# A change to a kernel

A Trainium2 kernel in raw Bass. Each change is traced through the code before it is run; then its result is given, and at the end why.

## The inputs

From the reference program:

~~~python
kernel_name = 'mk_decoder_preln_d1_seqx_r8_6cd3f8'
~~~

The reference program's inputs, by name, type and shape:

~~~text
x: float32 [8, 128, 256]
ctx_2048: float32 [8, 128, 256]
L0_attn_Wq: float32 [256, 256]
L0_attn_bq: float32 [256]
L0_attn_Wk: float32 [256, 64]
L0_attn_bk: float32 [64]
L0_attn_Wv: float32 [256, 64]
L0_attn_bv: float32 [64]
L0_attn_Wo: float32 [256, 256]
L0_attn_bo: float32 [256]
L0_ffn_gate_w: float32 [16, 256]
L0_ffn_sgate_w: float32 [1, 256]
L0_ffn_w13: float32 [16, 352, 256]
L0_ffn_w2: float32 [16, 256, 176]
L0_ffn_shared_gate_up_w: float32 [1408, 256]
L0_ffn_shared_down_w: float32 [256, 704]
~~~

## The kernel

This version passes the check below. Parts that the changes do not touch are left out, as marked.

~~~python
from contextlib import ExitStack
import numpy as np
import concourse.bass as bass
from concourse import mybir
F32 = mybir.dt.float32
F32R = mybir.dt.float32r
BF16 = mybir.dt.bfloat16
U32 = mybir.dt.uint32
U16 = mybir.dt.uint16
I32 = mybir.dt.int32
ALU = mybir.AluOpType
ACT = mybir.ActivationFunctionType
AX = mybir.AxisListType
B, T, D = 8, 128, 256
NH, DH, NG = 16, 16, 4
PAD = 32
BLK = 4
TILES = 4
STK = 64
KC = D // 128
QKV = NH * DH + 2 * NG * DH
ROT = NH * DH + NG * DH
TOPK = 4
NE, HE, HS = 16, 176, 704
SC = -(-HS // 128)
NCO = NE + 1
NG2 = NCO + 1
HALF = 512
NHALF = B * T // HALF
HB = B // NHALF
WROW = KC * 256 + D
GU = 2 * HE
REGION = B * T
ROWS = 64
NBLK = -(-((B * T * TOPK + NE * (ROWS - 1)) // ROWS) // 2)
RW = 3
RB = 4
PACK = 6
WORDS = -(-NBLK // PACK)
NEXP = WORDS * PACK
EMPTY = NE * REGION
PICKS = B * T * TOPK
YROW = PICKS + NBLK * 128
UNPLACED = float(2 ** 16)
XW = D + 2 * TOPK
NZERO = 3
LOT = 4
SCALE = DH ** -0.5
EPS = 1e-5
MASKED = -1e30
LATER = (slice(2, 4), slice(4, B))
WARM = (13, 3, 22, 3)
def decoder_layer(nc, x_in, ctx_in, ctxt_in, wqkv_in, bqkv_in, wo_in, bo_in, rope_in, masks_in, gate_in,
                  w13_in, w2_in, shared_in, ident_in, iota_in, tri_in, upto_in, picks_in, dump_in, packs_in, out):
    ctx = ExitStack()
    with ctx:
        def sb(name, shape, dt=F32):
            return ctx.enter_context(nc.sbuf_tensor(name, shape, dt))
        def bank(name, dt=F32):
            return ctx.enter_context(nc.psum_tensor(name, [128, 2048 // mybir.dt.size(dt)], dt))
        def sem(name):
            return ctx.enter_context(nc.semaphore(name))
        base = -(-nc.sbuf_base // 32) * 32
        cursor = [base]
        def place(name, shape, dt=F32):
            n = 1
            for extent in shape[1:]:
                n *= extent
            at = cursor[0]
            cursor[0] = at + -(-n * mybir.dt.size(dt) // 32) * 32
            return nc.alloc_sbuf_tensor_at(name, shape, dt, offset=at)
# ... lines 72 to 119 left out
        after = place("after", [NE, 2, 2 * NEXP])
# ... lines 121 to 188 left out
        cursor[0] = cross_at
        xb = place("xb", [128, RB, XW])
        w2 = place("w2", [128, NE, KC, D])
        xbt = place("xbt", [128, 2, KC, 128])
        sg = place("sg", [128, 2, HE])
        hb = place("hb", [128, 2, D])
        hbt = place("hbt", [128, 2, KC, 128])
        yb = place("yb", [128, RB, D])
        cursor[0] = max(cursor[0], after_cross)
        sb("slab", [128, (cursor[0] - base) // 4])
        x_slots = nc.dram_tensor("x_slots", [EMPTY + 128, XW], F32)
        y_picks = nc.dram_tensor("y_picks", [YROW, D], F32)
        keys_d = nc.dram_tensor("keys_d", [B, 2, 3, DH, 2 * BLK * 128], F32)
# ... lines 202 to 207 left out
        LOTS = (slice(0, LOT), slice(LOT, B - 1), slice(B - 1, B))
        LOGITS_AT, RANKS_AT, COUNTS_AT, TABLE_AT = (0, 0, 256), (128, 128, 296), 0, 16
        ps_r = [ps_x, ps_w, ps_w]
        def logits_of(i):
            n = LOTS[i].stop - LOTS[i].start
            return ps_r[i][:, LOGITS_AT[i]:LOGITS_AT[i] + NG2 * n].rearrange("p (b e) -> p b e", e=NG2)
        def ranks_of(i):
            n = LOTS[i].stop - LOTS[i].start
            return ps_r[i][:, RANKS_AT[i]:RANKS_AT[i] + NE * n].rearrange("p (b e) -> p b e", e=NE)
# ... lines 217 to 314 left out
        rows_added = sem("rows_added")
        xb_loaded = [sem(f"xb_loaded{r}") for r in range(RB)]
        w2_loaded = sem("w2_loaded")
        w2_odd_loaded = [sem(f"w2_odd_loaded{r}") for r in range(RW)]
        w13_odd_ready = sem("w13_odd_ready")
        yb_placed = [sem(f"yb_placed{r}") for r in range(RB)]
        hb_padded = sem("hb_padded")
        xbt_psum = sem("xbt_psum")
# ... lines 323 to 334 left out
        SELF, CROSS = 0, 1
        @block.sync
        def _(sp):
# ... lines 338 to 350 left out
            def store_keys(part, source):
                for half in range(2):
                    sp.dma_start(keys_d[:, half, part, :, :].rearrange("c d (q m) -> (d q) c m", q=BLK),
                                 source[64 * half:64 * half + 64, :, :].bitcast(F32)).then_inc(keys_stored, 16)
            def load_keys(c):
                if c:
                    sp.wait_ge(scores_psum[CROSS], 4 * c)
                for half in range(2):
                    sp.dma_start(ktc[STK * half:STK * half + 3 * DH, :, :, :].bitcast(F32).rearrange("p u j n -> p (u j n)"),
                                 keys_d[c, half].rearrange("s d m -> (s d) m")).then_inc(ktc_loaded, 16)
# ... lines 361 to 385 left out
            def load_down(n):
                if n >= RW:
                    sp.wait_ge(yb_psum, n - RW + 1)
                e = sp.value_load(table[0:1, n:n + 1], min_val=0, max_val=NE - 1)
                sp.dma_start(w2_odd[:, n % RW, :, :].rearrange("p k d -> p (k d)"),
                             w2_in[:, bass.ds(e, 1), :, :].rearrange("p e k d -> p (e k d)")).then_inc(w2_odd_loaded[n % RW], 16)
# ... lines 392 to 396 left out
            for n in range(NBLK):
                load_down(n)
            for r in range(RB):
                sp.wait_ge(yb_placed[r], 16 * len(range(r, NBLK, RB)))
            for b in range(B):
                sp.dma_start(yg[:, b, :, :], y_picks[T * TOPK * b:T * TOPK * (b + 1), :].rearrange("(p k) d -> p k d", k=TOPK)
# ... lines 403 to 408 left out
        def _(pool):
# ... lines 410 to 445 left out
            def inverse_deviation(kind, b):
                pool.wait_ge(ve_ready[kind], b + 1)
                pool.tensor_tensor(rstd2[:, kind:kind + 1], ve2[:, kind:kind + 1], expo[:, 0:1], ALU.pow
                                   ).then_inc(rstd_ready[kind], 1)
            def pad_context(c):
                if not isinstance(c, int) or c:
                    pool.wait_ge(values_psum[CROSS], 2 * c)
                pool.tensor_copy(c_pad[:, :, :, 0:DH],
                                 ctx_sb[:, bass.ds(c, 1), :].rearrange("p b (j g d) -> p (b j) g d", j=BLK, g=TILES)
                                 ).then_inc(c_pad_ready, 1)
            def split_shared(c):
                pool.wait_ge(sw_loaded, 16 * c + 16)
                pool.tensor_copy(sw_h[:, bass.ds(c, 1), :].rearrange("p c n -> p (c n)"), sw_raw[:, :]).then_inc(swh_ready, 1)
                pool.wait_ge(swh_ready, c + 1)
                pool.tensor_tensor(sw_l[:, bass.ds(c, 1), :].rearrange("p c n -> p (c n)"), sw_raw[:, :],
                                   sw_h[:, bass.ds(c, 1), :].rearrange("p c n -> p (c n)").bitcast(F32), ALU.subtract
                                   ).then_inc(swl_ready, 1)
            def keep_rows(b):
                pool.wait_ge(xn3_ready, b + 1)
                pool.tensor_copy(x[:, bass.ds(b, 1), 0:D].rearrange("p b d -> p (b d)"), xn3[:, :]).then_inc(xn3_kept, 1)
            def scatter(b):
                for k in range(TOPK):
                    pool.indirect_dma_start(x_slots[:, :], bass.IndirectOffsetOnAxis(slots[:, TOPK * b + k:TOPK * b + k + 1], 0),
                                            x[:, b, :], None).then_inc(scattered, 16)
            def iteration(t, cross_on, tail_on):
                if cross_on:
                    pad_context(t - 1)
                turn(t + 1)
                if tail_on:
                    inverse_deviation(CROSS, t - 2)
                    keep_rows(t - 2)
                    pool.wait_ge(qk_low, 2 * t + 4)
                    split_shared(t - 2)
                else:
                    pool.wait_ge(var1_ready, 2 + t)
                    pool.tensor_tensor(rstd1[:, LATER[t]], ve1[:, LATER[t]], expo[:, LATER[t]], ALU.pow
                                       ).then_inc(rstd1_ready, 1)
                inverse_deviation(SELF, t)
            iteration(0, False, False)
            iteration(1, True, False)
            with pool.Fori(2, B - 1) as t:
                iteration(t, True, True)
            pad_context(B - 2)
            pool.wait_ge(rows_zeroed, 16 * (NE + 1))
            pool.wait_ge(gate_loaded, 96)
            pool.wait_ge(xn3_kept, LOT)
            pool.wait_ge(slots_ready, 1)
            scatter(0)
            inverse_deviation(CROSS, B - 3)
            keep_rows(B - 3)
            split_shared(SC - 1)
            inverse_deviation(SELF, B - 1)
            scatter(1)
            pad_context(B - 1)
            inverse_deviation(CROSS, B - 2)
            keep_rows(B - 2)
            scatter(2)
            scatter(3)
            pool.wait_ge(xn3_kept, B - 1)
            pool.wait_ge(slots_ready, 2)
            scatter(4)
            inverse_deviation(CROSS, B - 1)
            keep_rows(B - 1)
            scatter(5)
            scatter(6)
            pool.wait_ge(xn3_kept, B)
            pool.wait_ge(slots_ready, 3)
            scatter(7)
            def place_rows(n):
                pool.wait_ge(yb_ready, n + 1)
                pool.wait_ge(ids_ready, n + 1)
                pool.indirect_dma_start(y_picks[:, :], bass.IndirectOffsetOnAxis(ids[:, n:n + 1], 0),
                                        yb[:, n % RB, :], None).then_inc(yb_placed[n % RB], 16)
            def gather_rows(n):
                if n >= RB:
                    pool.wait_ge(xbt_psum, n - RB + 1)
                    pool.wait_ge(ids_ready, n - RB + 1)
                pool.indirect_dma_start(xb[:, n % RB, :], None, x_slots[:, :],
                                        bass.IndirectOffsetOnAxis(rows[:, n:n + 1], 0)).then_inc(xb_loaded[n % RB], 16)
            pool.wait_ge(x3_ready, B)
            pool.wait_ge(table_ready, 1)
            pool.wait_ge(scattered, 16 * TOPK * B)
            for n in range(RB):
                gather_rows(n)
            for n in range(NBLK):
                if n + RB < NBLK:
                    gather_rows(n + RB)
                if n:
                    place_rows(n - 1)
            place_rows(NBLK - 1)
        @block.scalar
        def _(act):
            act.dma_start(ident[:, :], ident_in).then_inc(ident_loaded, 16)
            act.dma_start(bqkv[:, :], bqkv_in.partition_broadcast(128)).then_inc(rope_loaded, 16)
            act.dma_start(masks[:, :, :].bitcast(U16), masks_in).then_inc(masks_loaded, 16)
            act.dma_start(bo[:, :], bo_in.partition_broadcast(128)).then_inc(wo_loaded, 16)
            act.dma_start(wo[:, :, :], wo_in.rearrange("(k p) n -> p k n", p=128)).then_inc(wo_loaded, 16)
            def front_a(f):
                act.wait_ge(xt1_psum, f + 1)
                act.activation(xt1[:, :, :], ps_w[:, 0:KC * 128].rearrange("p (k n) -> p k n", k=KC), ACT.Copy
                               ).then_inc(xt1_ready, 1)
            def front_c(f, u):
                act.wait_ge(q_psum, 2 * f + u + 1)
                act.activation(qt[:, u, :, :], ps_q[:, :].rearrange("p (j n) -> p j n", j=BLK), ACT.Copy, scale=SCALE
                               ).then_inc(qt_ready, 1)
            def cross_q(c, u):
                act.wait_ge(qc_psum, 2 * c + u + 1)
                act.activation(qtc[:, u, :, :], ps_q[:, :].rearrange("p (j n) -> p j n", j=BLK), ACT.Copy, scale=SCALE
                               ).then_inc(qtc_ready, 1)
            def exps(kind, b, g):
                act.wait_ge(max_ready[kind], 4 * b + g + 1)
                for j in range(BLK):
                    ins = act.activation(probs[:, g, j, :], ps_s[g][:, 128 * j:128 * j + 128], ACT.Exp,
                                         bias=neg_max[:, g, j:j + 1])
                ins.then_inc(probs_ready[kind], 1)
            def take_probs_t(kind, b, g):
                act.wait_ge(probs_t_psum[kind], 4 * b + g + 1)
                act.activation(probs_t[:, g, :, :], ps_s[g].rearrange("p (j n) -> p j n", j=BLK), ACT.Copy
                               ).then_inc(probs_t_ready[kind][g // 2], 1)
            def take_values(kind, b):
                act.wait_ge(values_psum[kind], 2 * b + 2)
                act.activation((values_t if kind == SELF else values_tc)[:, :, :],
                               ps_o[:, :].rearrange("p (j n) -> p j n", j=BLK), ACT.Copy).then_inc(values_taken[kind], 1)
            def take_attn_t(b):
                act.wait_ge(attn_t_psum, b + 1)
                act.activation(attn_t[:, :, :], ps_x[:, 0:KC * 128].rearrange("p (k n) -> p k n", k=KC), ACT.Copy
                               ).then_inc(attn_t_ready, 1)
            def take_xth(b, source):
                act.wait_ge(xt3_psum, b + 1)
                act.activation(xth[:, :, bass.ds(b * T, T)],
                               source[:, 0:KC * 128].rearrange("p (k n) -> p k n", k=KC), ACT.Copy
                               ).then_inc(xth_ready, 1)
            def route_exps(i):
                bs = LOTS[i]
                act.wait_ge(shifted_ready, i + 1)
                act.activation(ex[:, bs, :], ex[:, bs, :], ACT.Exp).then_inc(exps_ready, 1)
                act.activation(ex_g[:, bs], logits_of(i)[:, :, NE], ACT.Exp, scale=-1.0).then_inc(exps_ready, 1)
            def iteration(t, cross_on, tail_on, lot=None):
                last = isinstance(t, int) and t == B - 1
                if tail_on:
                    take_values(CROSS, t - 2)
                if not last:
                    front_a(t + 1)
                for g in range(TILES):
                    exps(SELF, t, g)
                if lot is not None:
                    route_exps(lot)
                if cross_on:
                    cross_q(t - 1, 0)
                take_probs_t(SELF, t, 2)
                take_probs_t(SELF, t, 3)
                if cross_on:
                    cross_q(t - 1, 1)
                    exps(CROSS, t - 1, 0)
                take_values(SELF, t)
                if cross_on:
                    exps(CROSS, t - 1, 1)
                if tail_on:
                    take_xth(t - 2, ps_x)
                if cross_on:
                    exps(CROSS, t - 1, 2)
                    exps(CROSS, t - 1, 3)
                take_attn_t(t)
                if cross_on:
# ... lines 610 to 625 left out
            def gate(n):
                act.wait_ge(up_psum, 2 * n + 1)
                if n >= 2:
                    act.wait_ge(hid_ready, n - 1)
                act.activation(silu[:, n % 2, :], ps_g[n % 2][:, :], ACT.Silu).then_inc(silu_ready, 1)
            def high_hidden(n):
                act.wait_ge(hid_ready, n + 1)
                if n >= 2:
                    act.wait_ge(down_done, n - 1)
                act.activation(hid_h[:, n % 2, :], hid[:, n % 2, :], ACT.Copy).then_inc(hidh_ready, 1)
            def take_y(half):
                act.wait_ge(down_done, (half + 1) * SC)
                act.activation(y_t[:, 0, :], ps_y[0][:, :], ACT.Copy).then_inc(yt_ready, 1)
            take_values(CROSS, B - 2)
            for u in range(2):
                cross_q(B - 1, u)
            exps(CROSS, B - 1, 0)
            exps(CROSS, B - 1, 1)
            take_xth(B - 2, ps_x)
            exps(CROSS, B - 1, 2)
            exps(CROSS, B - 1, 3)
            route_exps(1)
            take_probs_t(CROSS, B - 1, 1)
            take_probs_t(CROSS, B - 1, 2)
            gate(0)
            take_values(CROSS, B - 1)
            high_hidden(0)
            gate(1)
            high_hidden(1)
            take_xth(B - 1, ps_w)
            gate(2)
            high_hidden(2)
            gate(3)
            route_exps(2)
            for n in range(3, SC):
                high_hidden(n)
                if n + 1 < SC:
                    gate(n + 1)
            take_y(0)
            def take_rows_t(n):
                act.wait_ge(xbt_psum, n + 1)
                if n >= 2:
                    act.wait_ge(gu_psum, n - 1)
                act.activation(xbt[:, n % 2, :, :], ps_xt[n % 2][:, 0:KC * 128].rearrange("p (k n) -> p k n", k=KC),
                               ACT.Copy).then_inc(xbt_ready, 1)
            def block_gate(n):
                act.wait_ge(gu_psum, n + 1)
                if n >= 2:
                    act.wait_ge(hb_ready, n - 1)
                act.activation(sg[:, n % 2, :], ps_gu[n % 2][:, 0:HE], ACT.Silu).then_inc(sg_ready, 1)
            def take_hidden_t(n):
                act.wait_ge(hbt_psum, n + 1)
                if n >= 2:
                    act.wait_ge(yb_psum, n - 1)
                act.activation(hbt[:, n % 2, :, :], ps_ht[n % 2][:, 0:KC * 128].rearrange("p (k n) -> p k n", k=KC),
                               ACT.Copy).then_inc(hbt_ready, 1)
            act.wait_ge(table_ready, 2)
            packed = [act.value_load(words[0:1, WORDS + i:WORDS + i + 1], min_val=0, max_val=NE ** PACK - 1) for i in range(WORDS)]
            number = act.alloc_register("expert_odd")
            def copy_up(n):
                act.reg_alu(number, packed[n // PACK], 4 * (n % PACK), ALU.logical_shift_right)
                act.reg_alu(number, number, NE - 1, ALU.bitwise_and)
                e = act.snap(number, min_val=0, max_val=NE - 1)
                if n >= 2:
                    act.wait_ge(gu_psum, n - 1)
                act.activation(w13_odd[:, n % 2, :, :], w13[:, bass.ds(e, 1), :, :].rearrange("p e k n -> p (e k) n"), ACT.Copy
                               ).then_inc(w13_odd_ready, 1)
            act.wait_ge(w13_loaded, 64)
            act.wait_ge(x2_ready, B)
            copy_up(0)
            copy_up(1)
            take_rows_t(0)
            take_rows_t(1)
            block_gate(0)
            copy_up(2)
            for n in range(NBLK):
                if n + 1 < NBLK:
                    block_gate(n + 1)
                take_hidden_t(n)
                if n + 2 < NBLK:
                    take_rows_t(n + 2)
                if n + 3 < NBLK:
                    copy_up(n + 3)
            gate(SC)
            for n in range(SC, 2 * SC):
                high_hidden(n)
                if n + 1 < 2 * SC:
                    gate(n + 1)
            take_y(1)
        @block.vector
        def _(dve):
            def one(ap, i):
                return ap[:, bass.ds(i, 1), :].rearrange("p b d -> p (b d)")
            links = [0]
            def link(ins):
                links[0] += 1
                ins.then_inc(chain1, 1)
                dve.wait_ge(chain1, links[0])
            def first_norms(bs):
                done = bs.start
                for b in range(bs.start, bs.stop):
                    dve.bn_stats(stat1[:, b, :], x[:, b, 0:D]).then_inc(stats1_ready, 1)
                for b in range(bs.start, bs.stop):
                    dve.wait_ge(stats1_ready, done + b + 1)
                    dve.bn_aggr(mv1[:, b, :], stat1[:, b, :]).then_inc(stats1_ready, 1)
                dve.wait_ge(stats1_ready, 2 * bs.stop)
                dve.tensor_scalar(ve1[:, bs], mv1[:, bs, 1], EPS, None, ALU.add).then_inc(var1_ready, 1)
            def front_n(f):
                if not isinstance(f, int) or f:
                    dve.wait_ge(xt1_psum, f)
                dve.tensor_scalar(xn1[:, :], one(x[:, :, 0:D], f), mv1[:, bass.ds(f, 1), 0], rstd1[:, bass.ds(f, 1)], ALU.subtract, ALU.mult).then_inc(xn1_ready, 1)
            def front_r(f):
                dve.wait_ge(qkv_psum, f + 1)
                dve.tensor_tensor(qkv[:, :], ps_w[:, 0:QKV], bqkv[:, :], ALU.add).then_inc(qkv_ready, 1)
            def stacks():
                nq = NH * DH
                return (qk[:, 0:nq].rearrange("p (h d) -> p h d", h=NH), qk[:, nq:ROT].rearrange("p (h d) -> p h d", h=NG),
                        q_stk[:, :, :].rearrange("p h (s d) -> p h s d", d=DH),
                        k_stk[:, :, :].rearrange("p h (s d) -> p h s d", d=DH))
            def front_p(f):
                queries, keys, q_parts, k_parts = stacks()
                dve.wait_ge(qk_ready, f + 1)
                dve.tensor_copy(q_parts[:, :, 0:2, :], queries.unsqueeze(2).broadcast_to([128, NH, 2, DH])
                                ).then_inc(qk_high, 1)
                dve.tensor_copy(k_parts[:, :, 0:3:2, :], keys.unsqueeze(2).broadcast_to([128, NG, 2, DH])
                                ).then_inc(qk_high, 1)
            def front_l(f):
                queries, keys, q_parts, k_parts = stacks()
                dve.wait_ge(qk_high, 2 * f + 2)
                dve.tensor_tensor(q_parts[:, :, 2, :], queries, q_parts[:, :, 0, :].bitcast(F32), ALU.subtract
                                  ).then_inc(qk_low, 1)
                dve.tensor_tensor(k_parts[:, :, 1, :], keys, k_parts[:, :, 0, :].bitcast(F32), ALU.subtract
                                  ).then_inc(qk_low, 1)
            def front_v(f):
                if not isinstance(f, int) or f:
                    dve.wait_ge(values_psum[SELF], 2 * f)
                dve.tensor_copy(v_pad[:, :, 0:DH], qkv[:, ROT:QKV].rearrange("p (g d) -> p g d", g=NG)
                                ).then_inc(v_ready, 1)
            def front_k(f):
                dve.wait_ge(k_psum, f + 1)
                dve.tensor_copy(kt[:, :, :], ps_w[:, 0:256].rearrange("p (u n) -> p u n", u=2)).then_inc(kt_ready, 1)
            def row_max(kind, b, g):
                dve.wait_ge(scores_psum[kind], 4 * b + g + 1)
                dve.tensor_reduce(neg_max[:, g, :], ps_s[g].rearrange("p (j n) -> p j n", j=BLK), AX.X, ALU.max,
                                  negate=True).then_inc(max_ready[kind], 1)
            def take_probs_t(kind, b, g):
                dve.wait_ge(probs_t_psum[kind], 4 * b + g + 1)
                dve.tensor_copy(probs_t[:, g, :, :], ps_s[g].rearrange("p (j n) -> p j n", j=BLK)
                                ).then_inc(probs_t_ready[kind][g // 2], 1)
            def normalise(kind, b, inverse, result):
                dve.wait_ge(rows_psum[kind], b + 1)
                heads = ps_o[:, :].rearrange("p (h c) -> p h c", h=NH)
                dve.reciprocal(inverse[:, :], heads[:, :, DH]).then_inc(inv_ready[kind], 1)
                dve.wait_ge(inv_ready[kind], b + 1)
                if kind == SELF:
                    heads = heads.rearrange("p (j g) c -> p j g c", j=BLK)
                    dve.tensor_tensor(result[:, :].rearrange("p (g j d) -> p j g d", g=NG, j=BLK), heads[:, :, :, 0:DH],
                                      inverse[:, :].rearrange("p (j g) -> p j g", j=BLK).unsqueeze(3).broadcast_to([128, BLK, NG, DH]),
# ... lines 784 to 788 left out
            def carry_wait(i):
                dve.memset(spare[:, i:i + 1], 0.0)
# ... lines 791 to 801 left out
            def cross_rows(b):
                normalise(CROSS, b, inv_c, attn_c)
                dve.wait_ge(attn_ready[CROSS], b + 1)
                dve.tensor_tensor(one(x2, b), attn_c[:, :], one(x2, b), ALU.add).then_inc(x3_ready, 1)
            def third_norm(b):
                dve.wait_ge(rstd_ready[CROSS], b + 1)
                dve.tensor_scalar(xn3[:, :], one(x2, b), mv2[:, CROSS, 0:1], rstd2[:, CROSS:CROSS + 1],
                                  ALU.subtract, ALU.mult).then_inc(xn3_ready, 1)
            def second_norm(b):
                dve.wait_ge(rstd_ready[SELF], b + 1)
                dve.tensor_scalar(xn2[:, :], one(x2, b), mv2[:, SELF, 0:1], rstd2[:, SELF:SELF + 1],
                                  ALU.subtract, ALU.mult).then_inc(xn2_ready, 1)
            def stack_queries(b):
                queries = xn2[:, :].rearrange("p (h d) -> p h d", h=NH)
                parts = qc_stk[:, :, :].rearrange("p h (s d) -> p h s d", d=DH)
                dve.wait_ge(xn2_ready, b + 1)
                dve.tensor_copy(parts[:, :, 0:3:2, :], queries.unsqueeze(2).broadcast_to([128, NH, 2, DH])
                                ).then_inc(xn2_high, 1)
                dve.wait_ge(xn2_high, b + 1)
                dve.tensor_tensor(parts[:, :, 1, :], queries, parts[:, :, 0, :].bitcast(F32), ALU.subtract
                                  ).then_inc(xn2_low, 1)
            def take_xtl(b, source):
                dve.wait_ge(xth_ready, b + 1)
                cols = bass.ds(b * T, T)
                dve.tensor_tensor(xtl[:, :, cols], source[:, 0:KC * 128].rearrange("p (k n) -> p k n", k=KC),
                                  xth[:, :, cols].bitcast(F32), ALU.subtract).then_inc(xtl_ready, 1)
            def over(ap, n):
                return ap.unsqueeze(2).broadcast_to([128, ap.shape[1], n])
            def route_shift(i):
                bs = LOTS[i]
                dve.wait_ge(logits_psum, i + 1)
                link(dve.tensor_reduce(top_l[:, bs], logits_of(i)[:, :, 0:NE], AX.X, ALU.max))
                dve.tensor_tensor(ex[:, bs, :], logits_of(i)[:, :, 0:NE], over(top_l[:, bs], NE), ALU.subtract
                                  ).then_inc(shifted_ready, 1)
# ... lines 836 to 852 left out
            def route_pick(i):
                bs = LOTS[i]
                nb = bs.stop - bs.start
                dve.tensor_tensor(coef[:, bs, :], top_v[:, bs, 0:TOPK], over(ex_inv[:, bs], TOPK), ALU.mult).then_inc(chain1, 1)
                links[0] += 1
                link(dve.tensor_tensor(picked[:, 0:nb, :, :], iota[:, :].unsqueeze(1).unsqueeze(1).broadcast_to([128, nb, TOPK, NE]),
                                       top_f[:, bs, 0:TOPK].unsqueeze(3).broadcast_to([128, nb, TOPK, NE]), ALU.is_equal))
                dve.tensor_reduce(mask[:, bs, :], picked[:, 0:nb, :, :].rearrange("p b k e -> p b e k"), AX.X, ALU.max
                                  ).then_inc(mask_ready, 1)
# ... lines 862 to 872 left out
            def iteration(t, cross_on, tail_on, lot=None):
                last = isinstance(t, int) and t == B - 1
                if cross_on:
                    second_norm(t - 1)
# ... lines 877 to 925 left out
                statistics(SELF, t)
                if isinstance(t, int) and t < B - 2:
                    dve.wait_ge(rstd1_ready, 2)
                if not isinstance(t, int) or t < B - 2:
# ... lines 930 to 959 left out
            def block_counts():
                dve.wait_ge(gate_loaded, 96)
                dve.wait_ge(counts_psum, 1)
                link(dve.tensor_scalar(counts_i[:, 0:1], ps_t[0:NE, COUNTS_AT:COUNTS_AT + 1], float(ROWS - 1), None, ALU.add))
                link(dve.tensor_scalar(counts_i[:, 1:2], counts_i[:, 0:1], 6, None, ALU.arith_shift_right))
                link(dve.tensor_copy(counts[:, 0:1], counts_i[:, 1:2]))
                dve.tensor_scalar(counts[:, 1:2], counts[:, 0:1], -float(ROWS), float(REGION), ALU.mult, ALU.add
                                  ).then_inc(counts_ready, 1)
            def blocks_after():
                dve.wait_ge(ends_psum, 1)
                numbers = upto[:, NE + 128:NE + 128 + 2 * NEXP]
                ends = ps_t[0:NE, COUNTS_AT + 2:COUNTS_AT + 3]
                dve.tensor_scalar(after[:, 0, :], numbers, ends, None, ALU.is_ge).then_inc(after_ready, 1)
                dve.tensor_scalar(after[:, 1, :], numbers, ends, counts[:, 1:2], ALU.is_ge, ALU.mult).then_inc(after_ready, 1)
# ... lines 974 to 988 left out
            def gated(n):
                dve.wait_ge(silu_ready, n + 1)
                dve.wait_ge(up_psum, 2 * n + 2)
                if n >= 2:
                    dve.wait_ge(hidh_ready, n - 1)
                    dve.wait_ge(hidl_ready, n - 1)
                dve.tensor_tensor(hid[:, n % 2, :], silu[:, n % 2, :], ps_u[n % 2][:, :], ALU.mult).then_inc(hid_ready, 1)
            def low_hidden(n):
                dve.wait_ge(hidh_ready, n + 1)
                dve.tensor_tensor(hid_l[:, n % 2, :], hid[:, n % 2, :], hid_h[:, n % 2, :].bitcast(F32), ALU.subtract
                                  ).then_inc(hidl_ready, 1)
            def finish(half):
                dve.wait_ge(down_done, (half + 1) * SC)
                dve.tensor_copy(y_t[:, 1, :], ps_y[1][:, :]).then_inc(yt_ready, 1)
            def add_shared(half, pair):
                m = 2 * half + pair
                dve.wait_ge(rows_turned, m + 1)
                for i in range(2):
                    b = 2 * m + i
                    ins = dve.scalar_tensor_tensor(x2[:, b, :], ps_rows[pair][:, D * i:D * i + D], sig[:, b:b + 1], x2[:, b, :],
                                                   ALU.mult, ALU.add)
                    ins.then_inc(rows_added, 1)
            second_norm(B - 1)
            stack_queries(B - 1)
            cross_rows(B - 2)
            statistics(CROSS, B - 2)
            third_norm(B - 2)
            row_max(CROSS, B - 1, 0)
            row_max(CROSS, B - 1, 1)
            take_xtl(B - 2, ps_x)
            row_max(CROSS, B - 1, 2)
            row_max(CROSS, B - 1, 3)
            route_shift(1)
            take_probs_t(CROSS, B - 1, 0)
            take_probs_t(CROSS, B - 1, 3)
            route_top(1)
            route_pick(1)
            gated(0)
            route_slots(1)
            cross_rows(B - 1)
            statistics(CROSS, B - 1)
            low_hidden(0)
            third_norm(B - 1)
            gated(1)
            low_hidden(1)
            take_xtl(B - 1, ps_w)
            gated(2)
            low_hidden(2)
            gated(3)
            route_shift(2)
            low_hidden(3)
            route_top(2)
            route_pick(2)
            gated(4)
            route_slots(2)
            low_hidden(4)
            block_counts()
            gated(5)
            blocks_after()
            low_hidden(5)
            block_table()
            dve.wait_ge(x3_ready, B)
            dve.memset(hb[:, :, HE:D], 0.0).then_inc(hb_padded, 1)
            finish(0)
            for pair in range(2):
                add_shared(0, pair)
            def block_hidden(n):
                dve.wait_ge(sg_ready, n + 1)
                if n >= 2:
                    dve.wait_ge(hbt_psum, n - 1)
                dve.tensor_tensor(hb[:, n % 2, 0:HE], sg[:, n % 2, :], ps_gu[n % 2][:, HE:GU], ALU.mult).then_inc(hb_ready, 1)
            def take_block(n):
                dve.wait_ge(yb_psum, n + 1)
                if n >= RB:
                    dve.wait_ge(yb_placed[n % RB], 16 * (n // RB))
                dve.tensor_copy(yb[:, n % RB, :], ps_yb[n % 2][:, 0:D]).then_inc(yb_ready, 1)
            def block_ids(n):
                dve.wait_ge(xb_loaded[n % RB], 16 * (n // RB + 1))
                link(dve.scalar_tensor_tensor(found[:, n % 2, :], xb[:, n % RB, D:D + TOPK], of_block[:, n:n + 1],
                                              xb[:, n % RB, D + TOPK:XW], ALU.is_equal, ALU.mult))
                link(dve.tensor_reduce(offset[:, n % 2:n % 2 + 1], found[:, n % 2, :], AX.X, ALU.add))
                dve.scalar_tensor_tensor(ids[:, n:n + 1], offset[:, n % 2:n % 2 + 1], UNPLACED, dump[:, n:n + 1], ALU.add, ALU.min
                                         ).then_inc(ids_ready, 1)
            dve.wait_ge(table_ready, 4)
            block_hidden(0)
            block_ids(0)
            for n in range(NBLK):
                if n + 1 < NBLK:
                    block_hidden(n + 1)
                if n + 1 < NBLK:
                    block_ids(n + 1)
                if n >= 1:
                    take_block(n - 1)
            take_block(NBLK - 1)
            def combine(first, last):
                for b, k in (divmod(i, TOPK) for i in range(first, last)):
                    if k == 0:
                        dve.wait_ge(gathered[b], 16)
                    ins = dve.scalar_tensor_tensor(x2[:, b, :], yg[:, b, k, :], coef[:, b, k:k + 1], x2[:, b, :],
                                                   ALU.mult, ALU.add)
                    if k == TOPK - 1 and b < HB:
                        ins.then_inc(x_out_ready, 1)
                    else:
                        link(ins)
            dve.wait_ge(rows_added, HB)
            gated(SC)
            for n in range(SC, 2 * SC):
                low_hidden(n)
                if n + 1 < 2 * SC:
                    gated(n + 1)
                combine(6 * (n - SC), min(6 * (n - SC) + 6, B * TOPK))
            finish(1)
            for pair in range(2):
                m = 2 + pair
                dve.wait_ge(rows_turned, m + 1)
                for i in range(2):
                    b = 2 * m + i
                    dve.scalar_tensor_tensor(x2[:, b, :], ps_rows[pair][:, D * i:D * i + D], sig[:, b:b + 1], x2[:, b, :],
                                             ALU.mult, ALU.add).then_inc(x_out_ready, 1)
        @block.tensor
        def _(pe):
            def front_a(f):
                pe.wait_ge(xn1_ready, f + 1)
                if not isinstance(f, int) or f >= 2:
                    pe.wait_ge(x2_ready, f - 1)
                for k in range(KC):
                    ins = pe.transpose(ps_w[:, 128 * k:128 * k + 128], xn1[:, 128 * k:128 * k + 128], ident[:, :])
                ins.then_inc(xt1_psum, 1)
            def front_b(f):
                pe.wait_ge(xt1_ready, f + 1)
                for k in range(KC):
                    ins = pe.matmul(ps_w[:, 0:QKV], xt1[:, k, :], wqkv[:, k, :], start=k == 0, stop=k == KC - 1)
                ins.then_inc(qkv_psum, 1)
            def stacked(parts, first):
                return parts[:, first:first + 2, :].rearrange("p h s -> p (h s)").bitcast(F32)
            def front_c(f, u):
                pe.wait_ge(qk_low, 2 * f + 2)
                if u:
                    pe.wait_ge(qt_ready, 2 * f + 1)
                elif not isinstance(f, int) or f >= 2:
                    pe.wait_ge(qtc_ready, 2 * (f - 1))
                for j in range(BLK):
                    first = 2 * BLK * u + 2 * j
                    ins = pe.transpose(ps_q[:, 128 * j:128 * j + 128], stacked(q_stk, first), ident[:, :])
                ins.then_inc(q_psum, 1)
                if u == 0:
                    for v in range(2):
                        ins = pe.transpose(ps_w[:, 128 * v:128 * v + 128], stacked(k_stk, 2 * v), ident[:, :])
                    ins.then_inc(k_psum, 1)
            def scores(kind, b, u):
                queries = qt if kind == SELF else qtc
                for g in (2 * u, 2 * u + 1):
                    pe.matmul(ps_s[g], ident_b[:, :], masks[:, kind, :], start=True, stop=False)
                for j in range(BLK):
                    for g in (2 * u, 2 * u + 1):
                        rows = slice(STK * (g % 2), STK * (g % 2) + STK)
                        keys = kt[rows, u, :] if kind == SELF else ktc[rows, u, j, :]
                        ins = pe.matmul(ps_s[g][:, 128 * j:128 * j + 128], queries[rows, u, j, :], keys,
                                        start=False, stop=j == BLK - 1)
                        if j == BLK - 1:
                            ins.then_inc(scores_psum[kind], 1)
            def transpose_probs(kind, b, g):
                pe.wait_ge(probs_ready[kind], 4 * b + g + 1)
                for j in range(BLK):
                    ins = pe.transpose(ps_s[g][:, 128 * j:128 * j + 128], probs[:, g, j, :], ident[:, :])
                ins.then_inc(probs_t_psum[kind], 1)
            def values(kind, b, u):
                pe.wait_ge(probs_t_ready[kind][u], 2 * b + 2)
                pe.wait_ge(v_ready, b + 1)
                for g in (2 * u, 2 * u + 1):
                    out_rows = slice(PAD * g, PAD * g + PAD)
                    ins = pe.matmul(ps_o[out_rows, :], v_pad[:, g, :],
                                    probs_t[:, g, :, :].rearrange("p j n -> p (j n)"), start=True, stop=True)
                ins.then_inc(values_psum[kind], 1)
# ... lines 1163 to 1172 left out
            def turn_values(kind, b):
                pe.wait_ge(values_taken[kind], b + 1)
                for j in range(BLK):
                    ins = pe.transpose(ps_o[:, 128 * j:128 * j + 128], (values_t if kind == SELF else values_tc)[:, j, :],
                                       ident[:, :])
                ins.then_inc(rows_psum[kind], 1)
            def turn_attn(b):
                pe.wait_ge(attn_ready[SELF], b + 1)
                for k in range(KC):
                    ins = pe.transpose(ps_x[:, 128 * k:128 * k + 128], attn[:, 128 * k:128 * k + 128], ident[:, :])
                ins.then_inc(attn_t_psum, 1)
            def project(b):
                pe.wait_ge(attn_t_ready, b + 1)
                if isinstance(b, int) and b == B - 1:
                    pe.wait_ge(x2_ready, b)
                else:
                    pe.wait_ge(kt_ready, b + 2)
                for k in range(KC):
                    ins = pe.matmul(ps_w[:, 0:D], attn_t[:, k, :], wo[:, k, :], start=k == 0, stop=k == KC - 1)
                ins.then_inc(wo_psum, 1)
# ... lines 1193 to 1202 left out
            def third_norm(b, target):
                pe.wait_ge(xn3_ready, b + 1)
                for k in range(KC):
                    ins = pe.transpose(target[:, 128 * k:128 * k + 128], xn3[:, 128 * k:128 * k + 128], ident[:, :])
                ins.then_inc(xt3_psum, 1)
            def three(outs, pairs_h, pairs_l, first, last):
                n = len(pairs_h)
                todo = [(pairs_h[k][0], pairs_h[k][1]) for k in range(n)]
                todo += [(pairs_h[k][0], pairs_l[k][1]) for k in range(n)]
                todo += [(pairs_l[k][0], pairs_h[k][1]) for k in range(n)]
                for i, (w, m) in enumerate(todo):
                    ins = pe.matmul(outs, w, m, start=first and i == 0, stop=last and i == len(todo) - 1,
                                    skip_group_check=not (first and last))
                return ins
            def logits(i):
# ... lines 1218 to 1242 left out
            def iteration(t, cross_on, tail_on, lot=None):
                c = t - 1
                last = isinstance(t, int) and t == B - 1
                pe.wait_ge(qt_ready, 2 * t + 1)
                pe.wait_ge(kt_ready, t + 1)
# ... lines 1248 to 1303 left out
            def count_experts():
                for b in range(B):
                    ins = pe.matmul(ps_t[0:NE, COUNTS_AT:COUNTS_AT + 1], mask[:, b, :], tri[:, 1, 0:1],
                                    start=b == 0, stop=b == B - 1)
                ins.then_inc(counts_psum, 1)
            def block_ends():
                pe.wait_ge(counts_ready, 1)
                pe.matmul(ps_t[0:NE, COUNTS_AT + 2:COUNTS_AT + 3], upto[:, 0:NE], counts[:, 0:1], start=True, stop=True
                          ).then_inc(ends_psum, 1)
# ... lines 1313 to 1335 left out
            def keep_clock(n):
                for _ in range(n):
                    pe.matmul(ps_s[0], zero_b[:, 0:128], zero_b[:, 0:HALF], start=True, stop=True)
# ... lines 1339 to 1360 left out
            def down(n):
                c = n % SC
                pe.wait_ge(hidl_ready, n + 1)
                for m in range(KC):
                    rows = slice(KC * 256 + 128 * m, KC * 256 + 128 * m + 128)
                    ins = three(ps_y[m][:, :], [(sw_h[:, c, rows], hid_h[:, n % 2, :])],
                                [(sw_l[:, c, rows], hid_l[:, n % 2, :])], c == 0, c == SC - 1)
                ins.then_inc(down_done, 1)
            def turn_rows(half, pair):
                m = 2 * half + pair
                pe.wait_ge(yt_ready, 2 * half + 2)
                for i in range(2):
                    for k in range(KC):
                        at = T * (2 * pair + i)
                        ins = pe.transpose(ps_rows[pair][:, D * i + 128 * k:D * i + 128 * k + 128], y_t[:, k, at:at + T],
                                           ident[:, :])
                ins.then_inc(rows_turned, 1)
# ... lines 1378 to 1392 left out
            rows_of(1)
            ranks(1)
            turn_values(CROSS, B - 1)
            rows_of(2)
            pe.wait_ge(attn_ready[CROSS], B)
            down(0)
            third_norm(B - 1, ps_w)
            rows_of(3)
            down(1)
            logits(2)
            rows_of(4)
            down(2)
            ranks(2)
            count_experts()
            rows_of(5)
            down(3)
            block_ends()
            down(4)
            block_table()
            down(5)
            pe.wait_ge(table_ready, 2)
            for pair in range(2):
                turn_rows(0, pair)
            packed = [pe.value_load(words[0:1, i:i + 1], min_val=0, max_val=NE ** PACK - 1) for i in range(WORDS)]
            experts = {}
            def unpack(n):
                r = pe.alloc_register(f"expert{n}")
                pe.reg_alu(r, packed[n // PACK], 4 * (n % PACK), ALU.logical_shift_right)
                pe.reg_alu(r, r, NE - 1, ALU.bitwise_and)
                experts[n] = pe.snap(r, min_val=0, max_val=NE - 1)
            unpack(0)
            unpack(1)
            def turn_block(n):
                pe.wait_ge(xb_loaded[n % RB], 16 * (n // RB + 1))
                if n >= 2:
                    pe.wait_ge(xbt_ready, n - 1)
                for k in range(KC):
                    ins = pe.transpose(ps_xt[n % 2][:, 128 * k:128 * k + 128], xb[:, n % RB, 128 * k:128 * k + 128], ident[:, :])
                ins.then_inc(xbt_psum, 1)
            def block_up(n):
                pe.wait_ge(xbt_ready, n + 1)
                if n >= 2:
                    pe.wait_ge(hb_ready, n - 1)
                pe.wait_ge(w13_odd_ready, n + 1)
                for k in range(KC):
                    pe.matmul(ps_gu[n % 2][0:ROWS, 0:GU], xbt[:, n % 2, k, 0:ROWS],
                              w13[:, bass.ds(experts[n], 1), k, :].rearrange("p e n -> p (e n)"), start=k == 0, stop=k == KC - 1)
                    ins = pe.matmul(ps_gu[n % 2][ROWS:128, 0:GU], xbt[:, n % 2, k, ROWS:128], w13_odd[:, n % 2, k, :],
                                    start=k == 0, stop=k == KC - 1)
                ins.then_inc(gu_psum, 1)
            def turn_hidden(n):
                pe.wait_ge(hb_ready, n + 1)
                if n >= 2:
                    pe.wait_ge(hbt_ready, n - 1)
                for k in range(KC):
                    ins = pe.transpose(ps_ht[n % 2][:, 128 * k:128 * k + 128], hb[:, n % 2, 128 * k:128 * k + 128], ident[:, :])
                ins.then_inc(hbt_psum, 1)
            def block_down(n):
                pe.wait_ge(hbt_ready, n + 1)
                pe.wait_ge(w2_odd_loaded[n % RW], 16 * (n // RW + 1))
                if n >= 2:
                    pe.wait_ge(yb_ready, n - 1)
                for k in range(KC):
                    pe.matmul(ps_yb[n % 2][0:ROWS, 0:D], hbt[:, n % 2, k, 0:ROWS],
                              w2[:, bass.ds(experts[n], 1), k, :].rearrange("p e n -> p (e n)"), start=k == 0, stop=k == KC - 1)
                    ins = pe.matmul(ps_yb[n % 2][ROWS:128, 0:D], hbt[:, n % 2, k, ROWS:128], w2_odd[:, n % RW, k, :],
                                    start=k == 0, stop=k == KC - 1)
                ins.then_inc(yb_psum, 1)
            pe.wait_ge(hid_ready, SC)
            pe.wait_ge(w13_loaded, 64)
            pe.wait_ge(hb_padded, 1)
            turn_block(0)
            turn_block(1)
            block_up(0)
            pe.wait_ge(rows_added, HB)
            pe.wait_ge(w2_loaded, 64)
            for n in range(NBLK):
                if n + 1 < NBLK:
                    block_up(n + 1)
                if n + 2 < NBLK:
                    unpack(n + 2)
                turn_hidden(n)
                if n + 2 < NBLK:
                    turn_block(n + 2)
                if n >= 1:
                    block_down(n - 1)
            block_down(NBLK - 1)
            pe.wait_ge(xbt_ready, NBLK)
            pe.wait_ge(hb_ready, NBLK)
            rows_of(SC)
            pe.wait_ge(hbt_ready, NBLK)
            for n in range(SC, 2 * SC):
                if n + 1 < 2 * SC:
                    rows_of(n + 1)
                down(n)
            pe.wait_ge(yb_ready, NBLK)
            for pair in range(2):
                turn_rows(1, pair)
def bf16_bits(table):
    return (table.astype(np.float32).view(np.uint32) >> 16).astype(np.uint16)
def lay_out(inputs):
    a = {k: np.asarray(v) for k, v in inputs.items()}
    f = np.float32
    got = {"x_in": a["x"], "ctx_in": a["ctx_2048"]}
    keys = a["ctx_2048"].reshape(B, T, BLK, 2, 2, DH).transpose(4, 5, 3, 2, 0, 1)
    keys = keys.reshape(2, DH, BLK, 2, B, T).transpose(0, 1, 2, 4, 3, 5)
    got["ctxt_in"] = keys.reshape(128, B, 2 * T)
    heads = np.arange(NH).reshape(2, 2, BLK).transpose(0, 2, 1).reshape(-1)
    columns = (heads[:, None] * DH + np.arange(DH)).reshape(-1)
    got["wqkv_in"] = np.concatenate([a["L0_attn_Wq"][:, columns], a["L0_attn_Wk"], a["L0_attn_Wv"]], axis=1)
    got["bqkv_in"] = np.concatenate([a["L0_attn_bq"][columns], a["L0_attn_bk"], a["L0_attn_bv"]])
    got["wo_in"] = a["L0_attn_Wo"]
    got["bo_in"] = a["L0_attn_bo"]
    half = DH // 2
    freq = (1.0 / f(10000.0) ** (np.arange(half, dtype=f) * f(2.0) / f(DH))).astype(f)
    angle = (np.arange(T, dtype=f)[:, None] * freq[None, :]).astype(f)
    cos, sin = np.cos(angle).astype(f), np.sin(angle).astype(f)
    heads = ROT // DH
    got["rope_in"] = np.stack([np.tile(np.concatenate([cos, cos], 1), (1, heads)),
                               np.tile(np.concatenate([-sin, sin], 1), (1, heads))], axis=1).astype(f)
    i, j = np.arange(T)[:, None], np.arange(T)[None, :]
    seen = [(i >= j) & ((j >= i - 64) | (j < 4)), i >= j]
    got["masks_in"] = np.stack([np.tile(np.where(s, 0.0, MASKED), (1, BLK)) for s in seen], axis=1)
    got["masks_in"] = bf16_bits(got["masks_in"])
    got["gate_in"] = np.concatenate([a["L0_ffn_gate_w"], a["L0_ffn_sgate_w"], np.zeros((1, D), f)]).T
    w13, w2 = a["L0_ffn_w13"], a["L0_ffn_w2"]
    got["w13_in"] = w13.transpose(0, 2, 1).reshape(NE, KC, 128, GU).transpose(2, 0, 1, 3)
    none = np.zeros((NE, KC * 128 - HE, D), f)
    got["w2_in"] = np.concatenate([w2.transpose(0, 2, 1), none], axis=1).reshape(NE, KC, 128, D).transpose(2, 0, 1, 3)
    none = np.zeros((SC * 128 - HS, D), f)
    shared = a["L0_ffn_shared_gate_up_w"]
    g = np.concatenate([shared[:HS], none])
    u = np.concatenate([shared[HS:], none])
    d = np.concatenate([a["L0_ffn_shared_down_w"].T, none])
    gu = np.stack([g.reshape(SC, 128, KC, 128), u.reshape(SC, 128, KC, 128)], axis=1)
    gu = gu.transpose(0, 4, 3, 1, 2).reshape(SC, 128, KC * 256)
    got["shared_in"] = np.concatenate([gu, d.reshape(SC, 128, D)], axis=2)
    got["tri_in"] = bf16_bits(np.stack([i.T > i, np.ones((T, T))], axis=0).transpose(1, 0, 2).astype(f))
    n = np.arange(2 * NEXP, dtype=f)
    e = np.arange(NE)
    got["upto_in"] = np.concatenate([e[:, None] <= e[None, :], np.ones((NE, 128)), np.tile(n, (NE, 1))], axis=1).astype(f)
    pick = np.arange(PICKS, dtype=f).reshape(B, T, TOPK) - f(UNPLACED)
    got["picks_in"] = pick.transpose(1, 0, 2)
    p, m = np.arange(128)[:, None], np.arange(NBLK)[None, :]
    got["dump_in"] = np.concatenate([PICKS + p + 128 * m, ROWS * (2 * m + p // ROWS), p % ROWS], axis=1).astype(f)
    got["packs_in"] = (float(NE) ** (n % PACK)).astype(f)[None, :]
    got["ident_in"] = np.eye(128, dtype=f)
    got["iota_in"] = np.arange(NE, dtype=f)
    return {k: np.ascontiguousarray(v) for k, v in got.items()}
def kernel(**inputs):
    import concourse.bacc as bacc
    from concourse.bass_utils import run_bass_kernel_spmd
    arrays = lay_out(inputs)
    nc = bacc.Bacc("TRN2", target_bir_lowering=False, num_devices=1)
    args = {k: nc.dram_tensor(f"{k}_dram", v.shape, mybir.dt.from_np(v.dtype), kind="ExternalInput").ap()
            for k, v in arrays.items()}
    out = nc.dram_tensor("out_dram", (B, T, D), F32, kind="ExternalOutput").ap()
    decoder_layer(nc, out=out, **args)
    r = run_bass_kernel_spmd(nc, [{f"{k}_dram": v for k, v in arrays.items()}], core_ids=[0])
    return r.results[0]["out_dram"]
~~~

## The check

Each version is built for the chip and then run in the instruction-level simulator with its race detector on. The run must end, and the outputs must be finite and agree with the reference within bounds. A version can fail by a data race, a semaphore race, a deadlock, NaN or inf, wrong values, a read of memory that it has not written, or a refusal by the build. The simulator fills memory that was never written with NaN and refuses most reads of bytes that still belong to an earlier tile.

## Change 1, to the kernel above

~~~diff
--- before.py
+++ after.py
@@ -527,12 +527,14 @@
             pool.wait_ge(scattered, 16 * TOPK * B)
             for n in range(RB):
                 gather_rows(n)
-            for n in range(NBLK):
-                if n + RB < NBLK:
-                    gather_rows(n + RB)
-                if n:
-                    place_rows(n - 1)
-            place_rows(NBLK - 1)
+            for n in range(RB, NBLK):
+                gather_rows(n)
+                if n % 2 == 0:
+                    for i in (n - RB - 3, n - RB - 2):
+                        if i >= 0:
+                            place_rows(i)
+            for n in range(NBLK - RB - 3, NBLK):
+                place_rows(n)
         @block.scalar
         def _(act):
             act.dma_start(ident[:, :], ident_in).then_inc(ident_loaded, 16)
@@ -697,15 +699,21 @@
             take_rows_t(0)
             take_rows_t(1)
             block_gate(0)
+            take_rows_t(2)
             copy_up(2)
-            for n in range(NBLK):
-                if n + 1 < NBLK:
-                    block_gate(n + 1)
-                take_hidden_t(n)
-                if n + 2 < NBLK:
-                    take_rows_t(n + 2)
+            for n in range(0, NBLK, 2):
+                block_gate(n + 1)
                 if n + 3 < NBLK:
                     copy_up(n + 3)
+                if n + 2 < NBLK:
+                    block_gate(n + 2)
+                take_hidden_t(n)
+                take_hidden_t(n + 1)
+                for i in (n + 3, n + 4):
+                    if i < NBLK:
+                        take_rows_t(i)
+                if n + 4 < NBLK:
+                    copy_up(n + 4)
             gate(SC)
             for n in range(SC, 2 * SC):
                 high_hidden(n)
@@ -1072,13 +1080,14 @@
             dve.wait_ge(table_ready, 4)
             block_hidden(0)
             block_ids(0)
-            for n in range(NBLK):
-                if n + 1 < NBLK:
-                    block_hidden(n + 1)
-                if n + 1 < NBLK:
-                    block_ids(n + 1)
-                if n >= 1:
+            for n in range(0, NBLK, 2):
+                for i in (n + 1, n + 2):
+                    if i < NBLK:
+                        block_hidden(i)
+                        block_ids(i)
+                if n:
                     take_block(n - 1)
+                take_block(n)
             take_block(NBLK - 1)
             def combine(first, last):
                 for b, k in (divmod(i, TOPK) for i in range(first, last)):
@@ -1464,18 +1473,25 @@
             turn_block(0)
             turn_block(1)
             block_up(0)
+            unpack(2)
+            turn_block(2)
             pe.wait_ge(rows_added, HB)
             pe.wait_ge(w2_loaded, 64)
-            for n in range(NBLK):
-                if n + 1 < NBLK:
-                    block_up(n + 1)
-                if n + 2 < NBLK:
-                    unpack(n + 2)
+            for n in range(0, NBLK, 2):
+                for i in (n + 1, n + 2):
+                    if i < NBLK:
+                        block_up(i)
+                for i in (n + 3, n + 4):
+                    if i < NBLK:
+                        unpack(i)
                 turn_hidden(n)
-                if n + 2 < NBLK:
-                    turn_block(n + 2)
-                if n >= 1:
+                turn_hidden(n + 1)
+                for i in (n + 3, n + 4):
+                    if i < NBLK:
+                        turn_block(i)
+                if n:
                     block_down(n - 1)
+                block_down(n)
             block_down(NBLK - 1)
             pe.wait_ge(xbt_ready, NBLK)
             pe.wait_ge(hb_ready, NBLK)
~~~

### Trace

1. Hunks in the diff's order.
 - Pool: gathers run ahead. Places come in pairs after each even gather, then a tail `range(NBLK - RB - 3, NBLK)`. Touches `xb`, `yb`, `ids`, `xb_loaded`, `yb_placed`.
 - Scalar: `take_rows_t(2)` goes before the loop, and the loop does two blocks per trip. Touches `xbt`, `sg`, `hbt`, `w13_odd`.
 - Vector: two `block_hidden`/`block_ids` pairs, then two `take_block`. Touches `hb`, `found`, `offset`, `ids`, `yb`.
 - Tensor: `unpack(2)` and `turn_block(2)` go before the `rows_added` wait, then a two-block loop. Touches `ps_xt`, `ps_gu`, `ps_ht`, `ps_yb`, registers.

2. Size of the loops. 4096 + 16*63 = 5104; 5104 // 64 = 79; -(-79 // 2) = 40. `NBLK` is 40, even, so the unguarded `n + 1` reaches at most 39.

3. Coverage, Pool. Gathers 0..3, then 4..39. n=4 gives places -3, -2 (skipped); n=6 gives 0; n=8 gives 1, 2; n=38 gives 31, 32; the tail runs 33..39. Each place occurs once, in order.

4. Coverage, the rest.
 - PE: up 0, then 1,2 up to 39. Turns 0,1,2, then 3,4, with 39 at n=36. Hidden turns are in pairs. Downs are 0, then 1,2, up to 37,38 at n=38, then 39.
 - ACT: gates 0, then 1,2 up to 39. Rows 0,1,2, then 3,4 up to 39. Copies 0,1,2, then 3,4; at n=36 `copy_up(39)`.
 - DVE: hidden and ids 0, then pairs up to 39. Takes 0, then 1,2, up to 37,38, then 39.
 The counts that these three engines raise by 1 per block therefore still mean block number plus one.

5. Is an expert used before it is unpacked? `block_up(i)` at trip n needs n+1 and n+2. Before the loop 0,1,2 exist; trip 0 unpacks 3,4; trip 2 uses 3,4. The last unpack, 39, is at n=36 and is used at n=38. On ACT, `number` is rewritten only in `copy_up`, which snaps before its use. PE now carries experts n-1..n+4 plus up to seven packed words, about two more live values than before. The Trainium skill does not say how many registers exist; the number ever allocated is unchanged.

6. First trips on PE. `turn_block(2)` needs `xb_loaded[2]` at 16 and `xbt_ready >= 1`. Gather 2 is unconditional within the first four, and `take_rows_t(0)` needs only `xbt_psum >= 1`. Does it write a bank still held by `ps_rows` readers, being ahead of `rows_added`? It writes `ps_xt[0]`, which `turn_block(0)` already writes at the same side of that wait, and `xbt_ready >= 1` frees that content. No new bank is entered.

7. Trip 0. `block_up(2)` needs `xbt_ready >= 3`, `hb_ready >= 1`, `w13_odd_ready >= 3`. ACT issues gate(0), rows(2) with `gu_psum >= 1`, then copy(2) with `gu_psum >= 1`; all follow up(0). DVE hidden(0) follows gate(0). Up(2) goes. Gate(1), copy(3) (`gu_psum >= 2`), gate(2) (`gu_psum >= 3`, `hb_ready >= 1`) go. Hidden(2) needs `hbt_psum >= 1`: turn_hidden(0) needs only hidden(0). Turn_hidden(1) needs hidden(1), ahead of hidden(2) on DVE. No cycle. Turn(4) needs gather(4): `xbt_psum >= 1`, `ids_ready >= 1`, met by `block_ids(0)` before the loop.

8. Trip 2. Suspicion: ACT sits in `take_hidden_t(3)`, which waits `yb_psum >= 2` (down(1)), while PE places turns 5 and 6 before down(1).
 Turn(5) needs `xbt_ready >= 4` and turn(6) needs `xbt_ready >= 5`: rows 3 and 4, both issued by ACT in trip 0. Gathers 5 and 6 need `xbt_psum >= 3` and ids 0..2; ids(2) is in DVE trip 0. Down(1) needs `hbt_ready >= 2`, from trip 0. So down(1) does not depend on hidden_t(3). Down(2) needs `hbt_ready >= 3`, and of the downs hidden_t(2) waits only for down(0) (`yb_psum >= 1`). Closed.

9. General even n.
 - Up(n+2) needs rows(n+2), copy(n+2) and hidden(n): all in trip n-2 of ACT or DVE.
 - Those ACT rows sit behind hidden_t(n-1), which needs down(n-3) from PE trip n-2.
 - That down sits behind turn(n+2), which needs rows(n) (ACT trip n-4) and gather(n+2).
 - Gather(n+2) needs turn(n-2) and ids(n-2), both earlier.
 - Hidden(n+2) needs turn_hidden(n), which follows up(n+2) and needs hidden(n).
 - Down(n) needs `yb_ready >= n-1`, take(n-2), last in DVE trip n-2, which needs down(n-2) only.
 - `load_down(n)` waits down(n-3); down(n) waits its load.
 Every edge goes back.

10. Can Pool's delayed places block DVE? Take(n) needs place(n-4), issued after gather(n+2) when n is even; that gather needs only turn(n-2) and ids(n-2). For odd index n-1, place(n-5) is in the same pair. Conversely, gather(n+4) stands behind place(n-4), which needs take(n-4), from DVE trip n-4. At n=20: gather 24 behind place 16, take 16 in trip 16; take 20 needs place 16. At the end, take(37) needs place(33), which follows gather 39 (`xbt_psum >= 36`); take(39) needs place(35), which needs `yb_ready >= 36`. All reachable.

11. Slot reuse.
 - `xb`: gather(n) waits turn(n-4) by `xbt_psum >= n-3` and ids(n-4) by `ids_ready >= n-3`, both readers.
 - `xbt`: rows(n) waits up(n-2). `ps_xt`: turn(n) waits rows(n-2).
 - `ps_gu`: up(n) waits hidden(n-2), itself after gate(n-2).
 - `hb`, `ps_ht`, `hbt`, `ps_yb`: hidden(n) waits turn_hidden(n-2); turn_hidden(n) waits hidden_t(n-2); hidden_t(n) waits down(n-2); down(n) waits take(n-2).
 - `w13_odd`: copy(n) waits `gu_psum >= n-1`. `sg`: gate(n) waits `hb_ready >= n-1`.
 - `yb`: take(n) waits place(n-4) in full.
 The waits live inside the helpers, so the new issue order does not bypass them. PSUM alternation keeps two engines off one bank, which the Trainium skill's PSUM page requires by bank and quadrant.

12. Semaphore races. The DMA page warns against two in-flight DMAs sharing a semaphore. `xb_loaded[r]`: the next gather on r waits for both waiters' work (turn and ids). `yb_placed[r]`: place(n) follows take(n), which has waited for place(n-4) to reach its full 16. Only one DMA is ever in flight on each `xb_loaded[r]` and each `yb_placed[r]`.

13. DVE chains. `found` and `offset` keep their links; ids(n+1) uses the other half, and ids(n+2) comes after the links of ids(n+1). `links[0]` is counted in issue order, so each wait matches.

14. Tail. After the loop PE still waits `xbt_ready`, `hb_ready`, `hbt_ready` and `yb_ready` at 40 before reusing banks. `rows_of` is partly left out, but its position and guards are unchanged. SP's waits on `yb_placed`, ten places per slot, match step 3.

15. Weighing. No cycle, missing index or unguarded reuse was found. The riskiest new order is hidden_t(n+1) waiting for down(n-1) behind two extra turns; `take_rows_t(2)` before the loop closes it, by keeping rows one block further ahead. Remaining risk is in omitted bank aliases and register pressure. The forecast is a pass.

Verdict before the run: it passes the check (chance of passing: 90 in 100).

### Result

The version passed the check. It also gave the right result on a Trainium2 chip.

## Why change 1 passed

A near version deadlocked:

~~~text
DeadlockException: Deadlock detected!
simulate(): machine quiescent with 18 timeline(s) still parked — deadlock:
  Core 0: DVE waits for PL, PL waits for DVE.
  The program has branches, so an instruction said to be still to come may never run.
  Core 0: DVE is stuck at I-4044 (TensorCopy, kernel.py:1071): yb_placed2 (Sem225) is 128 and must be >= 144. PL I-1506 (DMACopy, kernel.py:517) would add 16, but comes 2 instructions after I-1503, where PL is stuck.
  Core 0: PL is stuck at I-1503 (EventSemaphore, just before kernel.py:517): yb_ready (Sem236) is 38 and must be >= 39. DVE I-4044 (TensorCopy, kernel.py:1071) would add 1, but DVE is stuck at it; 1 more instruction would add to it.
[cut]
~~~

From that version to this one:

~~~diff
--- before.py
+++ after.py
@@ -530,8 +530,9 @@
             for n in range(RB, NBLK):
                 gather_rows(n)
-                if n % 2 == 0 and n >= RB + 2:
-                    place_rows(n - RB - 2)
-                    place_rows(n - RB - 1)
-            for n in range(NBLK - RB, NBLK):
+                if n % 2 == 0:
+                    for i in (n - RB - 3, n - RB - 2):
+                        if i >= 0:
+                            place_rows(i)
+            for n in range(NBLK - RB - 3, NBLK):
                 place_rows(n)
         @block.scalar
~~~

The delicate place is Pool's hand-off between the paired placements inside the gather loop and the tail. Each of the 40 blocks must be placed exactly once, because `take_block(n)` waits `yb_placed[n % RB]` for `16 * (n // RB)` and SP waits `yb_placed[r]` for `16 * len(range(r, NBLK, RB))`.

In this version n = 38 gives `place_rows(31)` and `place_rows(32)`. The tail `range(NBLK - RB - 3, NBLK)` begins at 33, so nothing is skipped.

The near version placed `n - RB - 2` and `n - RB - 1`. Its last pair, at n = 38, was 32 and 33, yet its tail `range(NBLK - RB, NBLK)` began at 36. Blocks 34 and 35 were never placed.

The message fits exactly. Slot 2 had received blocks 2, 6, ..., 30, which is 8 * 16 = 128. `take_block(38)` needs 16 * 9 = 144, and only block 34 could supply the difference in time. DVE parks there with `yb_ready` at 38, while Pool waits for 39 in `place_rows(38)`, whose DMA I-1506 comes after that wait. Blocks 36 and 37 got through because 32 and 33 had filled slots 0 and 1 to 144.

The deciding rule comes from the code and is confirmed by the message: a cumulative wait needs every earlier increment on its slot. The one-index shift of the pairs was run only together with the new tail; each alone is not run.

The trace in hindsight. The forecast was right. Step 3 decided it: n = 38 gives 31 and 32, and the tail runs 33..39. Step 10 traced the same slot waits, through `take(39)` needing `place(35)`.

Step 11 is false in "PSUM alternation keeps two engines off one bank". PE, ACT and DVE all use the same `ps_gu[n % 2]`; the waits on `gu_psum`, `sg_ready` and `hb_ready` order them. Step 9 is false where it says that take(n-2) "needs down(n-2) only": from block 4 on, `take_block` also waits for the placement four blocks earlier, here place(n-6), a wait that step 10 does trace.

Step 15 ranked the hidden-turn order as riskiest, whereas the near run failed at the placement tail that step 3 had already closed. The doubts in steps 5 and 15 about register pressure and unseen bank aliases are settled for this version by the build, the simulator pass and the correct chip result.

To carry over. When a software-pipelined loop gets a new lag or is paired, write out the last indices of the loop and the first of the tail, and check that they meet, since a skipped block surfaces later as a cumulative wait that falls short, here a slot wait short by 16.
